# A change to a kernel

A Trainium2 kernel in raw Bass. Each change is traced through the code before it is run; then its result is given, and at the end why.

## The inputs

From the reference program:

~~~python
kernel_name = 'mk_seq_postln_d4_jaxref_r8_6eb67b'
~~~

The reference program's inputs, by name, type and shape:

~~~text
L0_attn_x: float32 [16, 256, 128]
L0_attn_Wq: float32 [128, 128]
L0_attn_bq: float32 [128]
L0_attn_Wk: float32 [128, 128]
L0_attn_bk: float32 [128]
L0_attn_Wv: float32 [128, 128]
L0_attn_bv: float32 [128]
L0_attn_Wo: float32 [128, 128]
L0_attn_bo: float32 [128]
L0_ffn_router_w: float32 [128, 8]
L0_ffn_w1: float32 [8, 128, 512]
L0_ffn_b1: float32 [8, 512]
L0_ffn_w2: float32 [8, 512, 128]
L0_ffn_b2: float32 [8, 128]
L1_attn_W: float32 [384, 128]
L1_attn_b: float32 [384]
L1_ffn_W_r: float32 [128, 128]
L1_ffn_W_k: float32 [128, 128]
L1_ffn_W_v: float32 [128, 128]
L1_ffn_mu_r: float32 [128]
L1_ffn_mu_k: float32 [128]
L2_attn_Wq: float32 [128, 128]
L2_attn_Wk: float32 [128, 128]
L2_attn_Wv: float32 [128, 128]
L2_attn_Wo: float32 [128, 128]
L2_ffn_W_r: float32 [128, 128]
L2_ffn_W_k: float32 [128, 128]
L2_ffn_W_v: float32 [128, 128]
L2_ffn_mu_r: float32 [128]
L2_ffn_mu_k: float32 [128]
L3_attn_W_q: float32 [128, 64]
L3_attn_W_k: float32 [128, 64]
L3_attn_W_v: float32 [128, 64]
L3_attn_W_o: float32 [64, 128]
L3_ffn_gate_w: float32 [16, 128]
L3_ffn_w1: float32 [16, 128, 512]
L3_ffn_w2: float32 [16, 512, 128]
~~~

## The kernel

This version passes the check below. Parts that the changes do not touch are left out, as marked.

~~~python
from contextlib import ExitStack
import numpy as np
import concourse.bass as bass
from concourse import mybir
P = 128
D = 128
SEQS = 16
S = 256
TILES = SEQS * S // P
HEADS = 16
DH = D // HEADS
SLOTS = 4
EPS = 1e-5
E0 = 8
# ... lines 15 to 19 left out
E3 = 16
CAP3 = 320
# ... lines 22 to 25 left out
U32 = mybir.dt.uint32
ALU = mybir.AluOpType
ACT = mybir.ActivationFunctionType
AX = mybir.AxisListType
# ... lines 30 to 35 left out
        self.n, self.slot, self.least, self.turn = n, slot, least, turn
    def back(self, k):
        return self.n - (k if isinstance(self.n, int) else min(k, self.least))
def sweep(eng, lags, step, n=SEQS, lead=0):
    def peeled(s):
        step(lambda k: Seq(s - k, (s - k) % SLOTS, s - k, (s - k) // SLOTS) if 0 <= s - k < n else None)
    first = lags - 1 + lead
    full = n - first
    for s in range(first):
        peeled(s)
    with eng.Fori(0, full // SLOTS) as i:
        for c in range(SLOTS):
            s0 = first + c
            step(lambda k: Seq(SLOTS * i + (s0 - k), (s0 - k) % SLOTS, s0 - k,
                               i + (s0 - k) // SLOTS))
    for s in range(first + full // SLOTS * SLOTS, n + lags - 1):
        peeled(s)
def behind(at, k):
    return lambda i: at(i + k)
def wait(eng, sem, n):
    if isinstance(n, int) and n <= 0:
        return
    eng.wait_ge(sem, n)
def wait_apart(eng, sem, n, passed):
    wait(eng, sem, n)
    eng.sem_inc(passed, 1)
def post_norm_stack(nc, x, mats, cols, rows, router0, pack0,
                    w_l3, wo_l3, gate, pack3, out):
    with ExitStack() as ctx:
        def sb(name, shape, dt=F32, at=ctx):
            return at.enter_context(nc.sbuf_tensor(name, shape, dt))
        def sem(name):
            return ctx.enter_context(nc.semaphore(name))
        xg = sb("xg", [P, TILES, D])
# ... lines 70 to 73 left out
        ident = sb("ident", [P, P])
# ... lines 75 to 81 left out
        xs = [sb(f"xs{i}", [P, 2, D]) for i in range(SLOTS)]
        xt = [sb(f"xt{i}", [P, 1 + S]) for i in range(SLOTS)]
        res = [sb(f"res{i}", [P, 2, D]) for i in range(SLOTS)]
        st = [sb(f"st{i}", [P, 2, 6]) for i in range(SLOTS)]
        mv = [sb(f"mv{i}", [P, 2, 2]) for i in range(SLOTS)]
# ... lines 87 to 92 stand in the diff
        rw0 = sb("rw0", [P, E0])
        rw3 = sb("rw3", [P, E3])
        wl = sb("wl", [P, 3, LD])
        wo = sb("wo", [P, D])
        iota_e = sb("iota_e", [P, EM])
        iota_g = sb("iota_g", [P, NG])
        base0 = sb("base0", [P, 2, E0])
        base3 = sb("base3", [P, 2, E3])
        dump = sb("dump", [P, TILES])
        upto16 = sb("upto16", [P, P], BF16)
        ones16 = sb("ones16", [P, P], BF16)
        zt = sb("zt", [P, CAP3])
        STACK, MAX_AT = 48, 96
        ks = [sb(f"ks{i}", [MAX_AT + 3, HEADS, S], BF16) for i in range(SLOTS)]
        va = [sb(f"va{i}", [P, 2, HEADS, 32]) for i in range(SLOTS)]
        with ExitStack() as mem:
            qs = [sb(f"qs{i}", [MAX_AT + 3, HEADS, S], BF16, mem) for i in range(SLOTS)]
            ex = [sb(f"ex{i}", [P, 4, S], F32, mem) for i in range(2)]
            qk = [sb(f"qk{i}", [P, 2, S], F32, mem) for i in range(2)]
            rem = [sb(f"rem{i}", [P, 2, S], F32, mem) for i in range(2)]
# ... lines 113 to 125 left out
        p0 = psum("p0", [P, 512])
        p1 = psum("p1", [P, 512])
# ... lines 128 to 130 left out
        passed = sem("passed")
# ... lines 132 to 134 left out
        x_in = sem("x_in")
# ... lines 136 to 140 left out
        res_sb = sem("res_sb")
# ... lines 142 to 145 left out
        ln_x = sem("ln_x")
# ... lines 147 to 149 left out
        qk_sb = sem("qk_sb")
        v_sb = sem("v_sb")
# ... lines 152 to 161 left out
        mt_sb = sem("mt_sb")
# ... lines 163 to 172 left out
        ont_sb = sem("ont_sb")
        y_ps = sem("y_ps")
        xb_sb = sem("xb_sb")
# ... lines 176 to 181 stand in the diff
            return wm[:, MATS.index(name), :]
# ... lines 183 to 211 left out
        def norm_apply(dve, q, done):
            dve.wait_ge(ln_rs, done + q.n + 1)
            for t in range(2):
                nc.vector.tensor_scalar(xg[:, bass.ds(2 * q.n + t, 1), :], res[q.slot][:, t:t + 1, :],
                                        mv[q.slot][:, t, 0:1], rstd[q.slot][:, t, :],
                                        ALU.subtract, ALU.mult).then_inc(ln_x, 1)
# ... lines 218 to 224 stand in the diff
                if (q := at(3)):
                    sp.wait_ge(mt_sb, a + q.n + 1)
# ... lines 227 to 232 stand in the diff
                                 parts[q.slot % 2][:, :, :, :].rearrange("p t i k -> p (t i) k")).then_inc(to_scr, 16)
                    wait_apart(sp, to_scr, 16 * (a + q.n + 1), passed)
                    wait_apart(sp, ts_ps, 16 * (a + q.back(3)), passed)
                    sp.wait_ge(qs_zero, SLOTS * (1 if a == 0 else 2))
                    for first, n_rows in ((0, 24), (24, 16), (40, 8)):
# ... lines 238 to 240 left out
                        sp.dma_start(ks[q.slot][first:first + n_rows, :, :].rearrange("r h k -> r (h k)"),
# ... lines 242 to 248 stand in the diff
                pe.wait_ge(mrows[q.slot], 32 * (a // SLOTS + q.turn + 1))
# ... lines 250 to 296 left out
            def between(at, j, u):
# ... lines 298 to 325 left out
                if (j, u) == (2, 0) and (q := at(0)):
                    if at(2):
                        pe.wait_ge(mt_sb, a + at(2).n + 1)
                    for t in range(2):
# ... lines 330 to 337 stand in the diff
                        if at(4):
                            pe.wait_ge(res_sb, n_of(layer) + at(4).n + 1)
                        if at(0):
                            pe.wait_ge(v_sb, 2 * (a + at(0).n + 1))
                            pe.wait_ge(qk_sb, 2 * (a + at(0).n + 1))
# ... lines 343 to 351 left out
            def step(at):
                for j in range(8):
                    for u in range(2):
                        if (q := at(2) if j >= T0 else at(3)):
                            scores_t(q, (j - T0) % 8, u)
                        if (q := at(1) if j >= M0 else at(2)):
                            scores_m(q, (j - M0) % 8, u)
# ... lines 359 to 368 stand in the diff
                for u in range(2):
                    act.wait_ge(ts_ps, 16 * (a + q.n) + 2 * j + u + 1)
                    nc.scalar.activation(ex[j % 2][:, 2 * u:2 * u + 2, lo:S],
                                         pt[:, u, :].rearrange("p (b k) -> p b k", k=S)[:, :, lo:S],
                                         ACT.Exp).then_inc(e_sb, 1)
            def step(at):
                for j in range(8):
# ... lines 376 to 389 left out
                    if j == 2 and (q := at(0)):
                        act.wait_ge(qk_sb, 2 * (a + q.n + 1))
                        wait(act, to_scr, 16 * (a + q.back(1)))
                        nc.scalar.copy(parts[q.slot % 2][:, 0, :, :], qk[q.slot % 2][:, :, :]).then_inc(part1, 1)
                    if j == 3 and (q := at(0)):
                        act.wait_ge(rest1, a + q.n + 1)
                        nc.scalar.copy(parts[q.slot % 2][:, 1, :, :], rem[q.slot % 2][:, :, :]).then_inc(part2, 1)
                    if j == 7 and (q := at(3)):
# ... lines 398 to 405 stand in the diff
                    wait(dve, m_parts, 4 * (a + q.back(1)))
                hi = P if causal and qt == 0 else S
# ... lines 408 to 427 left out
            def step(at):
                for j in range(8):
# ... lines 430 to 471 left out
                    if j == 6 and (q := at(3)):
                        dve.wait_ge(ot_ps, a + q.n + 1)
                        for t, bank in ((0, p0), (1, p1)):
# ... lines 475 to 481 left out
                            else:
                                nc.vector.reciprocal(r.unsqueeze(2), o[:, :, DH:DH + 1]).then_inc(o_rc2, 1)
                        for t, bank in ((0, p0), (1, p1)):
                            dve.wait_ge(o_rc2, 2 * (a + q.n) + t + 1)
                            o = bank[:, :].rearrange("p (h d) -> p h d", d=32)
                            nc.vector.tensor_tensor(on[q.slot % 2][:, t, :].rearrange("p (h d) -> p h d", h=HEADS),
# ... lines 488 to 500 stand in the diff
                    nc.gpsimd.tensor_tensor(rem[s][:, :, :], qk[s][:, :, :], parts[s][:, 0, :, :],
                                            ALU.subtract).then_inc(rest1, 1)
# ... lines 503 to 505 left out
                if layer == 0 and (q := at(3)):
                    pool.wait_ge(x_in, 16)
                    pool.wait_ge(rows_sb, len(ROWS))
                    wait(pool, res_sb, q.back(3))
                    for t in range(2):
# ... lines 511 to 517 stand in the diff
            v1 = [sb(f"v1_{i}", [P, 2, D], F32, mem) for i in range(2)]
# ... lines 519 to 527 left out
        def single_tensor(pe, g, n):
# ... lines 529 to 693 left out
            def step(at):
                at = behind(at, 1)
                if (q := at(1)):
                    s = q.slot % 2
                    pool.wait_ge(kr_sb, a + q.n + 1)
                    wait(pool, vf_ps, a + q.back(1))
                    nc.gpsimd.tensor_tensor(ka[s][:, :], kr[s][:, :], kr[s][:, :], ALU.mult).then_inc(ka_sb, 1)
                if (q := at(2)):
                    norm_rstd(pool, q, n)
            sweep(pool, 5, step)
        def norm_pool(pool, n, lags, lag):
            def step(at):
                if (q := at(lag)):
                    norm_rstd(pool, q, n)
# ... lines 708 to 854 left out
        def load_x_routed(sp, g, n, before, each):
            def step(at):
                if (q := at(0)):
                    wait_apart(sp, scattered[q.slot], before // SLOTS + each * q.turn, passed)
                    load_x(sp, q, g, n)
            sweep(sp, 3, step)
        def load_x_only(sp, lags, g, n):
            def step(at):
                if (q := at(0)):
                    load_x(sp, q, g, n)
            sweep(sp, lags, step)
        lg = [sb(f"lg{i}", [P, 2, EM]) for i in range(2)]
        top = [sb(f"top{i}", [P, 2, 8]) for i in range(2)]
        topi = [sb(f"topi{i}", [P, 2, 8], U32) for i in range(2)]
        topf = [sb(f"topf{i}", [P, 2, 8]) for i in range(2)]
        oh = [sb(f"oh{i}", [P, 2, 2, EM]) for i in range(2)]
        sel = [sb(f"sel{i}", [P, 2, EM], BF16) for i in range(SLOTS)]
        seen = [sb(f"seen{i}", [P, EM], BF16) for i in range(SLOTS)]
        rank = [sb(f"rank{i}", [P, 2, EM]) for i in range(2)]
        pick = [sb(f"pick{i}", [P, 2, 2, EM]) for i in range(2)]
        pl = [sb(f"pl{i}", [P, 4, 2]) for i in range(2)]
        gap = [sb(f"gap{i}", [P, 2, EM]) for i in range(2)]
        eg = [sb(f"eg{i}", [P, 2, EM]) for i in range(2)]
        place = [sb(f"place{i}", [P, 2, 2], U32) for i in range(SLOTS)]
        places = sb("places", [P, TILES, 2], U32)
        weight = sb("weight", [P, TILES, 2])
        xs0 = nc.dram_tensor("sorted0", (E0 * ROOM0 + 8 * S, D), F32).ap()
        ys0 = nc.dram_tensor("result0", (NG * S, D), F32).ap()
        xs3 = nc.dram_tensor("sorted3", (E3 * CAP3 + SEQS * S, D), F32).ap()
        ys3 = nc.dram_tensor("result3", (E3 * CAP3, D), F32).ap()
        DUMP = E3 * CAP3
        lg_ps, lg_sb, seen_sb, top_sb, topi_sb, topf_sb = (sem(s) for s in (
            "lg_ps", "lg_sb", "seen_sb", "top_sb", "topi_sb", "topf_sb"))
        oh_sb, sel_sb, rank_ps, rank_sb, pick_sb, pl_sb = (sem(s) for s in (
            "oh_sb", "sel_sb", "rank_ps", "rank_sb", "pick_sb", "pl_sb"))
        gap_sb, eg_sb, wt_sb, place_sb, zeroed = (sem(s) for s in (
            "gap_sb", "eg_sb", "wt_sb", "place_sb", "zeroed"))
        scattered = [sem(f"scattered{i}") for i in range(SLOTS)]
        def route_tensor(pe, a, g, E, rw):
            def step(at):
                if (q := at(0)):
# ... lines 896 to 911 stand in the diff
                    for t in range(2):
                        last = pe.matmul(p1[:, t * E:t * E + E], xt[q.slot][:, 1 + t * P:1 + t * P + P], rw[:, :],
                                         start=True, stop=True)
                    last.then_inc(lg_ps, 1)
            sweep(pe, 3, step)
        def route_scalar(act, a, g, E):
            def step(at):
# ... lines 919 to 1047 stand in the diff
        up_i = sb("up_i", [P, E0], I32)
        grp_i = sb("grp_i", [P, E0], I32)
        grp = sb("grp", [P, E0])
# ... lines 1051 to 1191 left out
            def step(at):
                if (q := at(1)):
                    wait(act, yt_ps, a + q.back(1))
                    for c in range(FC):
                        act.wait_ge(he_ps, 4 * (a + q.n) + c + 1)
                        nc.scalar.activation(he[q.slot % 2][:, c, 0:T], hb[c][:, 0:T], ACT.Gelu_apprx_tanh,
                                             bias=we[q.slot][:, B1_AT + c:B1_AT + c + 1] if biased else zero_col[:, :]
                                             ).then_inc(he_sb, 1)
# ... lines 1200 to 1224 left out
        part = [sb(f"part{i}", [P, 2, D]) for i in range(2)]
# ... lines 1226 to 1230 left out
            def step(at):
                if (q := at(3)):
                    norm_rstd(pool, q, n)
                if (q := at(1)):
                    pool.wait_ge(row_at, a + q.n + 1)
                    wait_apart(pool, res_sb, n + q.back(3), passed)
                    for t in range(2):
                        for i in range(choices):
                            pool.indirect_dma_start(
                                out=yr[q.slot][:, t, i, :], out_offset=None, in_=rows,
                                in_offset=bass.IndirectOffsetOnAxis(ap=at_row[q.slot][:, t, i:i + 1], axis=0)
                            ).then_inc(gathered[q.slot], 16)
# ... lines 1243 to 1273 left out
            def step(at):
                if (q := at(4)):
                    sp.wait_ge(ln_x, 2 * (n + q.n + 1))
                    sp.dma_start(out[bass.ds(2 * q.n, 2)].rearrange("t p d -> p t d"),
                                 xg[:, bass.ds(2 * q.n, 2), :]).then_inc(out_done, 16)
            sweep(sp, 5, step)
            sp.wait_ge(out_done, 16 * SEQS)
        N = SEQS
# ... lines 1282 to 1284 left out
        def _(sp):
# ... lines 1286 to 1295 left out
            sp.dma_start(xs3[0:E3 * CAP3, :].rearrange("n d -> (n d)").rearrange("(e p k) -> p e k", p=P, e=E3),
# ... lines 1297 to 1312 stand in the diff
        def _(pe):
            pe.wait_ge(w_in, W_IN)
            pe.wait_ge(consts, CONSTS)
# ... lines 1316 to 1343 stand in the diff
            for i in range(SLOTS):
# ... lines 1345 to 1349 left out
            nc.vector.tensor_scalar(omu[:, :], cv[:, COLS.index("mr1"):COLS.index("mr1") + 4], -1.0, 1.0,
                                    ALU.mult, ALU.add).then_inc(consts_v, 1)
            dve.wait_ge(rows_ps, 1)
            for i in range(len(ROWS)):
                nc.vector.tensor_copy(rowb[:, i, :], po0[:, i * D:i * D + D]).then_inc(rows_sb, 1)
# ... lines 1355 to 1369 stand in the diff
            experts_vector(dve, NG, CAP3, E3, False)
            gather_vector(dve, N, 7 * N, 1, 64 * N)
        @block.gpsimd
        def _(pool):
# ... lines 1374 to 1391 left out
            g.iota(iota_e[:, :], [[1, EM]], base=0, channel_multiplier=0, **ig).then_inc(consts, 1)
            g.iota(iota_g[:, :], [[1, NG]], base=0, channel_multiplier=0, **ig).then_inc(consts, 1)
# ... lines 1394 to 1405 stand in the diff
            gather_pool(pool, N, 7 * N, 1, ys3, 16 * (NG + E3), 64 * N)
_INS = ["x", "mats", "cols", "rows", "router0", "pack0", "w_l3", "wo_l3", "gate", "pack3"]
# ... lines 1408 to 1454 left out
~~~

## The check

Each version is built for the chip and then run in the instruction-level simulator with its race detector on. The run must end, and the outputs must be finite and agree with the reference within bounds. A version can fail by a data race, a semaphore race, a deadlock, NaN or inf, wrong values, a read of memory that it has not written, or a refusal by the build. The simulator fills memory that was never written with NaN and refuses most reads of bytes that still belong to an earlier tile. The race detector takes semaphore waits and drains, with what follows from them, as order. Queue order serves between TensorE's matmuls and transposes, except in the row-tile case below; on another engine it does not order a compute instruction's write after an earlier compute instruction's read, whatever the distance. It also counts as data races, when nothing orders them, two engines on one PSUM bank and 32-partition quadrant, reads included; two matmuls from different row tiles of one tiling mode into one bank and quadrant; and two Pool instructions in which different Q7 cores both read or both write the same 16 partitions, the cores being counted from each operand's start partition. A wait on an engine's compute instruction covers its earlier compute instructions. Most reads of SBUF or PSUM bytes last written under another tensor's name are refused, padding included.

## Change 1, to the kernel above

~~~diff
--- before.py
+++ after.py
@@ -87,6 +87,8 @@
         ve = [sb(f"ve{i}", [P, 2, 1]) for i in range(SLOTS)]
         rstd = [sb(f"rstd{i}", [P, 2, 1]) for i in range(SLOTS)]
         zero_col = sb("zero_col", [P, 1])
+        xr = [sb(f"xr{i}", [P, 2, D]) for i in range(SLOTS)]
+        xrt = [sb(f"xrt{i}", [P, S]) for i in range(2)]
         EM = max(E0, E3)
         NG = GROUPS0 + 1
         LD = 64
@@ -176,6 +178,8 @@
         W_IN = 16 * 8
         CONSTS = 11
         cleared = sem("cleared")
+        xr_loaded = [sem(f"xr_loaded{i}") for i in range(SLOTS)]
+        xrt_ps, xrt_sb = sem("xrt_ps"), sem("xrt_sb")
         qs_zero = sem("qs_zero")
         SPLITS = 16 * 6
         def mat(name):
@@ -218,7 +222,7 @@
         M0 = 1
         T0 = 4
         V0 = T0 + 1
-        def heads_sync(sp, a, g, n):
+        def heads_sync(sp, a, g, n, routed):
             def step(at):
                 if (q := at(0)):
                     load_x(sp, q, g, n)
@@ -227,6 +231,10 @@
                     for t in range(2):
                         sp.dma_start(qs[q.slot][MAX_AT:MAX_AT + 3, :, t * P:t * P + P],
                                      mt[q.slot % 2][STACK * t:STACK * t + STACK, :]).then_inc(mrows[q.slot], 16)
+                if routed and (q := at(5)):
+                    sp.wait_ge(ln_x, 2 * (n + q.n + 1))
+                    wait_apart(sp, scattered[q.slot], 64 * q.turn, passed)
+                    sp.dma_start(xr[q.slot][:, :, :], xg[:, bass.ds(2 * q.n, 2), :]).then_inc(xr_loaded[q.slot], 16)
                 if (q := at(1)):
                     sp.wait_ge(part3, a + q.n + 1)
                     sp.dma_start(scr[q.slot].rearrange("t i p k -> p (t i) k"),
@@ -242,7 +250,7 @@
                                      src.unsqueeze(0).to_broadcast([n_rows // DH, DH, HEADS * S])
                                      ).then_inc(stacked[q.slot], 16)
             sweep(sp, 6, step)
-        def heads_tensor(pe, a, g, causal, layer):
+        def heads_tensor(pe, a, g, causal, layer, routed):
             def scores_t(q, j, u):
                 b, kt = j // 2, j % 2
                 pe.wait_ge(stacked[q.slot], SPLITS * (a // SLOTS + q.turn + 1))
@@ -330,8 +338,39 @@
                         last = pe.matmul(p0[:, t * P:t * P + P], xt[q.slot][:, 1 + t * P:1 + t * P + P],
                                          mat(f"v{layer}"), start=True, stop=True)
                     last.then_inc(v_ps, 1)
+                if routed and (j, u) == (3, 0) and (q := at(5)):
+                    if at(0):
+                        pe.wait_ge(v_sb, 2 * (a + at(0).n + 1))
+                    elif at(2):
+                        pe.wait_ge(mt_sb, a + at(2).n + 1)
+                    if at(4):
+                        pe.wait_ge(ont_sb, a + at(4).n + 1)
+                    pe.wait_ge(xr_loaded[q.slot], 16 * (q.turn + 1))
+                    for t in range(2):
+                        last = pe.transpose(p0[:, t * P:t * P + P], xr[q.slot][:, t, :], ident[:, :])
+                    last.then_inc(xrt_ps, 1)
+                if routed and (j, u) == (4, 1):
+                    if (q := at(6)):
+                        if at(5):
+                            pe.wait_ge(xrt_sb, at(5).n + 1)
+                        ranks_tensor(pe, q, 0, E0, p0[:, S:S + 2 * E0])
+                    if (q := at(5)):
+                        pe.wait_ge(xrt_sb, q.n + 1)
+                        if at(0):
+                            pe.wait_ge(qk_sb, 2 * (a + at(0).n + 1))
+                        if at(4):
+                            pe.wait_ge(res_sb, n_of(layer) + at(4).n + 1)
+                        for t in range(2):
+                            last = pe.matmul(p1[:, t * E0:t * E0 + E0], xrt[q.slot % 2][:, t * P:t * P + P],
+                                             rw0[:, :], start=True, stop=True)
+                        last.then_inc(lg_ps, 1)
                 if j == 6 and (q := at(3)):
                     if u == 0:
+                        if routed and at(6):
+                            pe.wait_ge(rank_sb, at(6).n + 1)
+                        if routed and at(5):
+                            pe.wait_ge(xrt_sb, at(5).n + 1)
+                            pe.wait_ge(lg_sb, at(5).n + 1)
                         pe.wait_ge(o_sb, a + q.n + 1)
                         if at(2):
                             pe.wait_ge(mt_sb, a + at(2).n + 1)
@@ -359,10 +398,10 @@
                         between(at, j, u)
                     if (q := at(2) if j >= V0 else at(3)):
                         times_v(q, (j - V0) % 8)
-            sweep(pe, 5, step)
+            sweep(pe, 7 if routed else 5, step)
         def n_of(layer):
             return 0 if layer == 0 else 4 * SEQS
-        def heads_scalar(act, a, g, causal):
+        def heads_scalar(act, a, g, causal, routed):
             def exps(q, j):
                 wait(act, pv_ps, 8 * (a + q.n) + j - 1)
                 lo = P if causal and j % 2 else 0
@@ -398,8 +437,14 @@
                         act.wait_ge(ont_ps, a + q.n + 1)
                         wait(act, y_ps, a + q.back(1))
                         nc.scalar.copy(ont[q.slot % 2][:, :], p0[:, 0:S]).then_inc(ont_sb, 1)
-            sweep(act, 5, step)
-        def heads_vector(dve, a, n, causal, layer):
+                    if routed and j == 3 and (q := at(5)):
+                        act.wait_ge(xrt_ps, q.n + 1)
+                        wait(act, lg_ps, q.back(1))
+                        nc.scalar.copy(xrt[q.slot % 2][:, :], p0[:, 0:S]).then_inc(xrt_sb, 1)
+                    if routed and j == 4 and (q := at(6)):
+                        exp_gaps(act, q, 0, E0)
+            sweep(act, 7 if routed else 5, step)
+        def heads_vector(dve, a, n, causal, layer, routed):
             def row_max(q, j):
                 b, qt = j // 2, j % 2
                 if j == 0:
@@ -488,13 +533,25 @@
                                                     o[:, :, 0:DH],
                                                     rc[q.slot % 2][:, t, :].unsqueeze(2).to_broadcast([P, HEADS, DH]),
                                                     ALU.mult).then_inc(o_nrm, 1)
-            sweep(dve, 5, step)
-        def heads_pool(pool, a, n, layer):
+                    if routed:
+                        if j >= 5 and (q := at(5)):
+                            choose(dve, q, 0, E0, 2, j - 5)
+                        if j < 3 and (q := at(6)):
+                            choose(dve, q, 0, E0, 2, j + 3)
+                        if j >= 3 and (q := at(6)):
+                            put(dve, q, 0, E0, 2, base0, p0[:, S:S + 2 * E0], j - 3)
+                        if j < 2 and (q := at(7)):
+                            put(dve, q, 0, E0, 2, base0, p0[:, S:S + 2 * E0], j + 5)
+            sweep(dve, 8 if routed else 5, step)
+        def heads_pool(pool, a, n, layer, routed):
             for i in range(SLOTS):
                 nc.gpsimd.memset(qs[i][0:MAX_AT, :, :], 0.0).then_inc(qs_zero, 1)
             def step(at):
                 if (q := at(4)):
                     norm_rstd(pool, q, n)
+                if routed and (q := at(7)):
+                    wait_apart(pool, place_sb, q.n + 1, passed)
+                    scatter(pool, q, 0, xr, xs0)
                 if (q := at(0)):
                     s = q.slot % 2
                     pool.wait_ge(part1, a + q.n + 1)
@@ -511,7 +568,9 @@
                         ins = nc.gpsimd.tensor_tensor(xb[q.slot][:, t:t + 1, :], xg[:, bass.ds(2 * q.n + t, 1), :],
                                                       row("bo0").unsqueeze(1), ALU.add)
                     ins.then_inc(xb_sb, 1)
-            sweep(pool, 5, step)
+                if routed and (q := at(7)):
+                    scatter(pool, q, 1, xr, xs0)
+            sweep(pool, 8 if routed else 5, step)
         pt0, pt1, pm0, pm1, po0, po1 = (b[:, i, :] for b in (pt, pm, po) for i in range(2))
         with ExitStack() as mem:
             kq = [sb(f"kq{i}", [P, 2, S], F32, mem) for i in range(2)]
@@ -896,16 +955,7 @@
                     wait(pe, xt_sb, g + q.n)
                     transpose_x(pe, q, g)
                 if (q := at(1)):
-                    pe.wait_ge(sel_sb, a + q.n + 1)
-                    pe.wait_ge(seen_sb, a // SEQS + a + q.n + 1)
-                    wait(pe, rank_sb, a + q.n)
-                    s = sel[q.slot]
-                    pe.matmul(pt0[:, 0:E], upto16[:, :], s[:, 0, 0:E], start=True, stop=False)
-                    pe.matmul(pt0[:, 0:E], ones16[:, :], seen[q.slot][:, 0:E], start=False, stop=True)
-                    pe.matmul(pt0[:, E:2 * E], upto16[:, :], s[:, 1, 0:E], start=True, stop=False)
-                    pe.matmul(pt0[:, E:2 * E], ones16[:, :], s[:, 0, 0:E], start=False, stop=False)
-                    pe.matmul(pt0[:, E:2 * E], ones16[:, :], seen[q.slot][:, 0:E], start=False,
-                              stop=True).then_inc(rank_ps, 1)
+                    ranks_tensor(pe, q, a, E, pt0)
                 if (q := at(0)):
                     pe.wait_ge(xt_sb, g + q.n + 1)
                     wait(pe, lg_sb, a + q.n)
@@ -919,129 +969,165 @@
                 if (q := at(0)):
                     copy_xt(act, q, g)
                 if (q := at(1)):
-                    s = q.slot % 2
-                    act.wait_ge(gap_sb, 2 * (a + q.n + 1))
-                    nc.scalar.activation(eg[s][:, :, 0:E], gap[s][:, :, 0:E], ACT.Exp).then_inc(eg_sb, 1)
+                    exp_gaps(act, q, a, E)
             sweep(act, 3, step)
+        def choose(dve, q, a, E, choices, part):
+            s, k = q.slot % 2, a + q.n
+            if part == 0:
+                dve.wait_ge(lg_ps, k + 1)
+                nc.vector.tensor_copy(lg[s][:, :, 0:E], p1[:, 0:2 * E].rearrange("p (t e) -> p t e", t=2)
+                                      ).then_inc(lg_sb, 1)
+            elif part == 1:
+                wait_apart(dve, lg_sb, k + 1, passed)
+                for t in range(2):
+                    nc.vector.max(top[s][:, t, :], lg[s][:, t, 0:E]).then_inc(top_sb, 1)
+            elif part == 2:
+                for t in range(2):
+                    wait_apart(dve, top_sb, 2 * k + 1 + t, passed)
+                    nc.vector.max_index(topi[s][:, t, :], top[s][:, t, :], lg[s][:, t, 0:E]).then_inc(topi_sb, 1)
+            elif part == 3:
+                dve.wait_ge(topi_sb, 2 * (k + 1))
+                nc.vector.tensor_copy(topf[s][:, :, :], topi[s][:, :, :]).then_inc(topf_sb, 1)
+            elif part == 4:
+                dve.wait_ge(topf_sb, k + 1)
+                for i in range(2):
+                    for t in range(2):
+                        nc.vector.tensor_scalar(oh[s][:, i, t, 0:E], iota_e[:, 0:E], topf[s][:, t, i:i + 1],
+                                                None, ALU.is_equal).then_inc(oh_sb, 1)
+            elif part == 5:
+                dve.wait_ge(oh_sb, 4 * (k + 1))
+                if choices == 2:
+                    nc.vector.tensor_tensor(sel[q.slot][:, :, 0:E], oh[s][:, 0, :, 0:E], oh[s][:, 1, :, 0:E],
+                                            ALU.add).then_inc(sel_sb, 1)
+                else:
+                    nc.vector.tensor_copy(sel[q.slot][:, :, 0:E], oh[s][:, 0, :, 0:E]).then_inc(sel_sb, 1)
+                wait(dve, eg_sb, k - 1)
+                for t in range(2):
+                    nc.vector.tensor_scalar(gap[s][:, t, 0:E], lg[s][:, t, 0:E], top[s][:, t, 0:1], None,
+                                            ALU.subtract).then_inc(gap_sb, 1)
+        def put(dve, q, a, E, choices, base, bank, part):
+            s, k = q.slot % 2, a + q.n
+            sd = a // SEQS + k
+            r = bank.rearrange("p (t e) -> p t e", t=2)
+            both = pl[s][:, 0:2, :].rearrange("p a b -> p (a b)")
+            w0 = 5 * k if choices == 2 else 5 * SEQS + 7 * q.n
+            of_seq = bass.ds(2 * q.n, 2)
+            if part == 0:
+                dve.wait_ge(seen_sb, sd + 1)
+                dve.wait_ge(sel_sb, k + 1)
+                nc.vector.tensor_tensor(run[s][:, 0:E], seen[q.slot][:, 0:E], sel[q.slot][:, 0, 0:E],
+                                        ALU.add).then_inc(sel2_sb, 1)
+            elif part == 1:
+                dve.wait_ge(sel2_sb, k + 1)
+                nc.vector.tensor_tensor(seen[(q.slot + 1) % SLOTS][:, 0:E], run[s][:, 0:E],
+                                        sel[q.slot][:, 1, 0:E], ALU.add).then_inc(seen_sb, 1)
+            elif choices == 2:
+                e2 = sm[s][:, 0, :]
+                if part == 2:
+                    dve.wait_ge(rank_ps, k + 1)
+                    nc.vector.tensor_tensor(rank[s][:, :, 0:E], r, base[:, :, :], ALU.add).then_inc(rank_sb, 1)
+                    dve.wait_ge(eg_sb, k + 1)
+                    nc.vector.tensor_tensor(gs[s][:, :, 0:E], eg[s][:, :, 0:E], oh[s][:, 1, :, 0:E],
+                                            ALU.mult).then_inc(wt_sb, 1)
+                elif part == 3:
+                    dve.wait_ge(rank_sb, k + 1)
+                    for i in range(2):
+                        nc.vector.tensor_tensor(pick[s][:, i, :, 0:E], oh[s][:, i, :, 0:E], rank[s][:, :, 0:E],
+                                                ALU.mult).then_inc(pick_sb, 1)
+                    dve.wait_ge(wt_sb, w0 + 1)
+                    nc.vector.tensor_reduce(e2, gs[s][:, :, 0:E], AX.X, ALU.add).then_inc(wt_sb, 1)
+                elif part == 4:
+                    dve.wait_ge(pick_sb, 2 * (k + 1))
+                    nc.vector.tensor_reduce(both, pick[s][:, :, :, 0:E], AX.X, ALU.add).then_inc(pl_sb, 1)
+                    dve.wait_ge(wt_sb, w0 + 2)
+                    nc.vector.tensor_scalar(sm[s][:, 1, :], e2, 1.0, None, ALU.add).then_inc(wt_sb, 1)
+                elif part == 5:
+                    dve.wait_ge(pl_sb, k + 1)
+                    wait(dve, scattered[q.slot], 64 * q.turn)
+                    nc.vector.tensor_copy(place[q.slot][:, :, :], pl[s][:, 0:2, :]).then_inc(place_sb, 1)
+                    nc.vector.tensor_copy(places[:, of_seq, :].rearrange("p t c -> p c t"),
+                                          pl[s][:, 0:2, :]).then_inc(places_sb, 1)
+                    dve.wait_ge(wt_sb, w0 + 3)
+                    nc.vector.reciprocal(weight[:, of_seq, 0:1], sm[s][:, 1, :].unsqueeze(2)).then_inc(wt_sb, 1)
+                elif part == 6:
+                    dve.wait_ge(wt_sb, w0 + 4)
+                    nc.vector.tensor_tensor(weight[:, of_seq, 1:2], e2.unsqueeze(2), weight[:, of_seq, 0:1],
+                                            ALU.mult).then_inc(wt_sb, 1)
+            else:
+                keep, lost, all_e, inv_e = (sm[s][:, i, :] for i in range(4))
+                if part == 2:
+                    dve.wait_ge(rank_ps, k + 1)
+                    nc.vector.tensor_tensor(pick[s][:, 0, :, 0:E], oh[s][:, 0, :, 0:E], r,
+                                            ALU.mult).then_inc(rank_sb, 1)
+                    nc.vector.tensor_tensor(pick[s][:, 1, :, 0:E], oh[s][:, 0, :, 0:E], base[:, :, :],
+                                            ALU.mult).then_inc(pick_sb, 1)
+                    dve.wait_ge(eg_sb, k + 1)
+                    nc.vector.tensor_reduce(all_e, eg[s][:, :, 0:E], AX.X, ALU.add).then_inc(wt_sb, 1)
+                elif part == 3:
+                    dve.wait_ge(rank_sb, k + 1)
+                    dve.wait_ge(pick_sb, 2 * SEQS + q.n + 1)
+                    nc.vector.tensor_reduce(both, pick[s][:, :, :, 0:E], AX.X, ALU.add).then_inc(pl_sb, 1)
+                    dve.wait_ge(wt_sb, w0 + 1)
+                    nc.vector.reciprocal(inv_e, all_e).then_inc(wt_sb, 1)
+                elif part == 4:
+                    dve.wait_ge(pl_sb, k + 1)
+                    nc.vector.tensor_scalar(keep, pl[s][:, 0, :], float(CAP3), None, ALU.is_le).then_inc(wt_sb, 1)
+                    nc.vector.scalar_tensor_tensor(pl[s][:, 2, :], pl[s][:, 0, :], float(CAP3), pl[s][:, 1, :],
+                                                   ALU.min, ALU.add).then_inc(wt_sb, 1)
+                elif part == 5:
+                    dve.wait_ge(wt_sb, w0 + 4)
+                    nc.vector.tensor_tensor(lost, pl[s][:, 2, :], dump[:, of_seq], ALU.subtract).then_inc(wt_sb, 1)
+                    nc.vector.tensor_copy(places[:, of_seq, 0:1], pl[s][:, 2, :].unsqueeze(2)).then_inc(places_sb, 1)
+                    nc.vector.tensor_tensor(weight[:, of_seq, 0:1], inv_e.unsqueeze(2), keep.unsqueeze(2),
+                                            ALU.mult).then_inc(wt_sb, 1)
+                elif part == 6:
+                    dve.wait_ge(wt_sb, w0 + 6)
+                    nc.vector.tensor_tensor(pl[s][:, 3, :], lost, keep, ALU.mult).then_inc(wt_sb, 1)
+                elif part == 7:
+                    dve.wait_ge(wt_sb, w0 + 7)
+                    wait(dve, scattered[q.slot], 64 * (SEQS // SLOTS) + 32 * q.turn)
+                    nc.vector.tensor_tensor(place[q.slot][:, 0, :], pl[s][:, 3, :], dump[:, of_seq],
+                                            ALU.add).then_inc(place_sb, 1)
+        def count_from_zero():
+            nc.vector.memset(seen[0][:, :], 0.0).then_inc(seen_sb, 1)
         def route_vector(dve, a, E, choices, base):
-            nc.vector.memset(seen[0][:, :], 0.0).then_inc(seen_sb, 1)
-            def step(at):
-                if (q := at(0)):
-                    s, k = q.slot % 2, a + q.n
-                    dve.wait_ge(lg_ps, k + 1)
-                    nc.vector.tensor_copy(lg[s][:, :, 0:E], p1[:, 0:2 * E].rearrange("p (t e) -> p t e", t=2)
-                                          ).then_inc(lg_sb, 1)
-                    wait_apart(dve, lg_sb, k + 1, passed)
-                    for t in range(2):
-                        nc.vector.max(top[s][:, t, :], lg[s][:, t, 0:E]).then_inc(top_sb, 1)
-                    for t in range(2):
-                        wait_apart(dve, top_sb, 2 * k + 1 + t, passed)
-                        nc.vector.max_index(topi[s][:, t, :], top[s][:, t, :], lg[s][:, t, 0:E]).then_inc(topi_sb, 1)
-                    dve.wait_ge(topi_sb, 2 * (k + 1))
-                    nc.vector.tensor_copy(topf[s][:, :, :], topi[s][:, :, :]).then_inc(topf_sb, 1)
-                    dve.wait_ge(topf_sb, k + 1)
-                    for i in range(2):
-                        for t in range(2):
-                            nc.vector.tensor_scalar(oh[s][:, i, t, 0:E], iota_e[:, 0:E], topf[s][:, t, i:i + 1],
-                                                    None, ALU.is_equal).then_inc(oh_sb, 1)
-                    dve.wait_ge(oh_sb, 4 * (k + 1))
-                    if choices == 2:
-                        nc.vector.tensor_tensor(sel[q.slot][:, :, 0:E], oh[s][:, 0, :, 0:E], oh[s][:, 1, :, 0:E],
-                                                ALU.add).then_inc(sel_sb, 1)
-                    else:
-                        nc.vector.tensor_copy(sel[q.slot][:, :, 0:E], oh[s][:, 0, :, 0:E]).then_inc(sel_sb, 1)
-                    wait(dve, eg_sb, k - 1)
-                    for t in range(2):
-                        nc.vector.tensor_scalar(gap[s][:, t, 0:E], lg[s][:, t, 0:E], top[s][:, t, 0:1], None,
-                                                ALU.subtract).then_inc(gap_sb, 1)
-                    dve.wait_ge(gap_sb, 2 * (k + 1))
-                if (q := at(1)):
-                    s, k = q.slot % 2, a + q.n
-                    sd = a // SEQS + k
-                    nxt = (q.slot + 1) % SLOTS
-                    dve.wait_ge(seen_sb, sd + 1)
-                    nc.vector.tensor_tensor(rank[s][:, 0, 0:E], seen[q.slot][:, 0:E], sel[q.slot][:, 0, 0:E],
-                                            ALU.add).then_inc(sel2_sb, 1)
-                    dve.wait_ge(sel2_sb, k + 1)
-                    nc.vector.tensor_tensor(seen[nxt][:, 0:E], rank[s][:, 0, 0:E], sel[q.slot][:, 1, 0:E],
-                                            ALU.add).then_inc(seen_sb, 1)
-                    dve.wait_ge(seen_sb, sd + 2)
-                    dve.wait_ge(rank_ps, k + 1)
-                    r = pt0[:, 0:2 * E].rearrange("p (t e) -> p t e", t=2)
-                    if choices == 2:
-                        nc.vector.tensor_tensor(rank[s][:, :, 0:E], r, base[:, :, :], ALU.add).then_inc(rank_sb, 1)
-                        dve.wait_ge(rank_sb, k + 1)
-                        for i in range(2):
-                            nc.vector.tensor_tensor(pick[s][:, i, :, 0:E], oh[s][:, i, :, 0:E], rank[s][:, :, 0:E],
-                                                    ALU.mult).then_inc(pick_sb, 1)
-                        dve.wait_ge(pick_sb, 2 * (k + 1))
-                        nc.vector.tensor_reduce(pl[s][:, 0:2, :].rearrange("p a b -> p (a b)"),
-                                                pick[s][:, :, :, 0:E], AX.X, ALU.add).then_inc(pl_sb, 1)
-                        dve.wait_ge(pl_sb, k + 1)
-                        wait(dve, scattered[q.slot], 64 * q.turn)
-                        nc.vector.tensor_copy(place[q.slot][:, :, :], pl[s][:, 0:2, :]).then_inc(place_sb, 1)
-                        nc.vector.tensor_copy(places[:, bass.ds(2 * q.n, 2), :].rearrange("p t c -> p c t"),
-                                              pl[s][:, 0:2, :]).then_inc(places_sb, 1)
-                        dve.wait_ge(eg_sb, k + 1)
-                        e2 = sm[s][:, 0, :]
-                        nc.vector.tensor_tensor(gs[s][:, :, 0:E], eg[s][:, :, 0:E], oh[s][:, 1, :, 0:E],
-                                                ALU.mult).then_inc(wt_sb, 1)
-                        dve.wait_ge(wt_sb, 5 * q.n + 1)
-                        nc.vector.tensor_reduce(e2, gs[s][:, :, 0:E], AX.X, ALU.add).then_inc(wt_sb, 1)
-                        dve.wait_ge(wt_sb, 5 * q.n + 2)
-                        nc.vector.tensor_scalar(sm[s][:, 1, :], e2, 1.0, None, ALU.add).then_inc(wt_sb, 1)
-                        dve.wait_ge(wt_sb, 5 * q.n + 3)
-                        nc.vector.reciprocal(weight[:, bass.ds(2 * q.n, 2), 0:1],
-                                             sm[s][:, 1, :].unsqueeze(2)).then_inc(wt_sb, 1)
-                        dve.wait_ge(wt_sb, 5 * q.n + 4)
-                        nc.vector.tensor_tensor(weight[:, bass.ds(2 * q.n, 2), 1:2], e2.unsqueeze(2),
-                                                weight[:, bass.ds(2 * q.n, 2), 0:1], ALU.mult).then_inc(wt_sb, 1)
-                    else:
-                        w0 = 5 * SEQS + 7 * q.n
-                        nc.vector.tensor_tensor(pick[s][:, 0, :, 0:E], oh[s][:, 0, :, 0:E], r,
-                                                ALU.mult).then_inc(rank_sb, 1)
-                        nc.vector.tensor_tensor(pick[s][:, 1, :, 0:E], oh[s][:, 0, :, 0:E], base[:, :, :],
-                                                ALU.mult).then_inc(pick_sb, 1)
-                        dve.wait_ge(rank_sb, k + 1)
-                        dve.wait_ge(pick_sb, 2 * SEQS + q.n + 1)
-                        nc.vector.tensor_reduce(pl[s][:, 0:2, :].rearrange("p a b -> p (a b)"),
-                                                pick[s][:, :, :, 0:E], AX.X, ALU.add).then_inc(pl_sb, 1)
-                        dve.wait_ge(pl_sb, k + 1)
-                        keep, lost = sm[s][:, 0, :], sm[s][:, 1, :]
-                        nc.vector.tensor_scalar(keep, pl[s][:, 0, :], float(CAP3), None, ALU.is_le).then_inc(wt_sb, 1)
-                        nc.vector.scalar_tensor_tensor(pl[s][:, 2, :], pl[s][:, 0, :], float(CAP3), pl[s][:, 1, :],
-                                                       ALU.min, ALU.add).then_inc(wt_sb, 1)
-                        dve.wait_ge(wt_sb, w0 + 2)
-                        nc.vector.tensor_copy(places[:, bass.ds(2 * q.n, 2), 0:1],
-                                              pl[s][:, 2, :].unsqueeze(2)).then_inc(places_sb, 1)
-                        nc.vector.tensor_tensor(lost, pl[s][:, 2, :], dump[:, bass.ds(2 * q.n, 2)],
-                                                ALU.subtract).then_inc(wt_sb, 1)
-                        dve.wait_ge(wt_sb, w0 + 3)
-                        nc.vector.tensor_tensor(pl[s][:, 3, :], lost, keep, ALU.mult).then_inc(wt_sb, 1)
-                        dve.wait_ge(wt_sb, w0 + 4)
-                        dve.wait_ge(scattered[q.slot], 64 * (SEQS // SLOTS) + 32 * q.turn)
-                        nc.vector.tensor_tensor(place[q.slot][:, 0, :], pl[s][:, 3, :], dump[:, bass.ds(2 * q.n, 2)],
-                                                ALU.add).then_inc(place_sb, 1)
-                        dve.wait_ge(eg_sb, k + 1)
-                        nc.vector.tensor_reduce(sm[s][:, 2, :], eg[s][:, :, 0:E], AX.X, ALU.add).then_inc(wt_sb, 1)
-                        dve.wait_ge(wt_sb, w0 + 5)
-                        nc.vector.reciprocal(sm[s][:, 3, :], sm[s][:, 2, :]).then_inc(wt_sb, 1)
-                        dve.wait_ge(wt_sb, w0 + 6)
-                        nc.vector.tensor_tensor(weight[:, bass.ds(2 * q.n, 2), 0:1], sm[s][:, 3, :].unsqueeze(2),
-                                                keep.unsqueeze(2), ALU.mult).then_inc(wt_sb, 1)
+            count_from_zero()
+            def step(at):
+                for part in range(8):
+                    if (q := at(0)):
+                        choose(dve, q, a, E, choices, part)
+                    if (q := at(1)):
+                        put(dve, q, a, E, choices, base, pt0[:, 0:2 * E], part)
             sweep(dve, 3, step)
+        def ranks_tensor(pe, q, a, E, bank):
+            pe.wait_ge(sel_sb, a + q.n + 1)
+            pe.wait_ge(seen_sb, a // SEQS + a + q.n + 1)
+            wait(pe, rank_sb, a + q.n)
+            s, before = sel[q.slot], seen[q.slot][:, 0:E]
+            pe.matmul(bank[:, 0:E], upto16[:, :], s[:, 0, 0:E], start=True, stop=False)
+            pe.matmul(bank[:, 0:E], ones16[:, :], before, start=False, stop=True)
+            pe.matmul(bank[:, E:2 * E], upto16[:, :], s[:, 1, 0:E], start=True, stop=False)
+            pe.matmul(bank[:, E:2 * E], ones16[:, :], s[:, 0, 0:E], start=False, stop=False)
+            pe.matmul(bank[:, E:2 * E], ones16[:, :], before, start=False, stop=True).then_inc(rank_ps, 1)
+        def exp_gaps(act, q, a, E):
+            s = q.slot % 2
+            act.wait_ge(gap_sb, 2 * (a + q.n + 1))
+            nc.scalar.activation(eg[s][:, :, 0:E], gap[s][:, :, 0:E], ACT.Exp).then_inc(eg_sb, 1)
+        def scatter(pool, q, i, rows_of, rows):
+            for t in range(2):
+                pool.indirect_dma_start(
+                    out=rows, out_offset=bass.IndirectOffsetOnAxis(ap=place[q.slot][:, i, t:t + 1], axis=0),
+                    in_=rows_of[q.slot][:, t, :], in_offset=None).then_inc(scattered[q.slot], 16)
         sm = [sb(f"sm{i}", [P, 4, 2]) for i in range(2)]
         gs = [sb(f"gs{i}", [P, 2, EM]) for i in range(2)]
+        run = [sb(f"run{i}", [P, EM]) for i in range(2)]
         sel2_sb, places_sb = sem("sel2_sb"), sem("places_sb")
         def route_pool(pool, a, choices, rows):
             def step(at):
                 if (q := at(2)):
                     wait_apart(pool, place_sb, a + q.n + 1, passed)
                     for i in range(choices):
-                        for t in range(2):
-                            pool.indirect_dma_start(
-                                out=rows, out_offset=bass.IndirectOffsetOnAxis(ap=place[q.slot][:, i, t:t + 1], axis=0),
-                                in_=xs[q.slot][:, t, :], in_offset=None).then_inc(scattered[q.slot], 16)
+                        scatter(pool, q, i, xs, rows)
             sweep(pool, 3, step)
         count_f = sb("count_f", [P, E0])
         count_i = sb("count_i", [P, E0], I32)
@@ -1297,16 +1383,15 @@
                          zt[:, :].unsqueeze(1).to_broadcast([P, E3, CAP3])).then_inc(zeroed, 16)
             sp.dma_start(xs0[E0 * ROOM0:E0 * ROOM0 + 8 * S, :].rearrange("(e p r) d -> p e (r d)", p=P, e=8),
                          zt[:, 0:2 * D].unsqueeze(1).to_broadcast([P, 8, 2 * D])).then_inc(zeroed, 16)
-            heads_sync(sp, 0, 0, 0)
-            load_x_routed(sp, N, N, 0, 64)
+            heads_sync(sp, 0, 0, 0, True)
             list_sync(sp)
             experts_sync(sp, 0, True)
-            load_x_only(sp, 4, 2 * N, 2 * N)
-            load_x_only(sp, 4, 3 * N, 3 * N)
-            heads_sync(sp, N, 4 * N, 4 * N)
-            load_x_only(sp, 4, 5 * N, 5 * N)
-            load_x_only(sp, 4, 6 * N, 6 * N)
-            load_x_routed(sp, 7 * N, 7 * N, 64 * N, 32)
+            load_x_only(sp, 4, N, 2 * N)
+            load_x_only(sp, 4, 2 * N, 3 * N)
+            heads_sync(sp, N, 3 * N, 4 * N, False)
+            load_x_only(sp, 4, 4 * N, 5 * N)
+            load_x_only(sp, 4, 5 * N, 6 * N)
+            load_x_routed(sp, 6 * N, 7 * N, 64 * N, 32)
             experts_sync(sp, NG, False)
             store_out(sp, 7 * N)
         @block.tensor
@@ -1316,28 +1401,26 @@
             pe.wait_ge(consts_v, CONSTS_V)
             pe.matmul(po0[:, 0:3 * D], ones[0:1, :], row1[:, :], start=True, stop=True).then_inc(rows_ps, 1)
             pe.wait_ge(rows_sb, len(ROWS))
-            heads_tensor(pe, 0, 0, False, 0)
-            route_tensor(pe, 0, N, E0, rw0)
+            heads_tensor(pe, 0, 0, False, 0, True)
             list_tensor(pe)
             experts_tensor(pe, 0, S, NG)
-            single_tensor(pe, 2 * N, 2 * N)
-            mixing_tensor(pe, 0, 3 * N, 1)
-            heads_tensor(pe, N, 4 * N, True, 2)
-            mixing_tensor(pe, N, 5 * N, 2)
-            linear_tensor(pe, 6 * N, 6 * N)
-            route_tensor(pe, N, 7 * N, E3, rw3)
+            single_tensor(pe, N, 2 * N)
+            mixing_tensor(pe, 0, 2 * N, 1)
+            heads_tensor(pe, N, 3 * N, True, 2, False)
+            mixing_tensor(pe, N, 4 * N, 2)
+            linear_tensor(pe, 5 * N, 6 * N)
+            route_tensor(pe, N, 6 * N, E3, rw3)
             experts_tensor(pe, NG, CAP3, E3)
         @block.scalar
         def _(act):
-            heads_scalar(act, 0, 0, False)
-            route_scalar(act, 0, N, E0)
+            heads_scalar(act, 0, 0, False, True)
             experts_scalar(act, 0, S, NG, True)
-            single_scalar(act, 2 * N)
-            mixing_scalar(act, 0, 3 * N, 1)
-            heads_scalar(act, N, 4 * N, True)
-            mixing_scalar(act, N, 5 * N, 2)
-            linear_scalar(act, 6 * N)
-            route_scalar(act, N, 7 * N, E3)
+            single_scalar(act, N)
+            mixing_scalar(act, 0, 2 * N, 1)
+            heads_scalar(act, N, 3 * N, True, False)
+            mixing_scalar(act, N, 4 * N, 2)
+            linear_scalar(act, 5 * N)
+            route_scalar(act, N, 6 * N, E3)
             experts_scalar(act, NG, CAP3, E3, False)
         @block.vector
         def _(dve):
@@ -1355,15 +1438,15 @@
             dve.wait_ge(rows_sb, len(ROWS))
             dve.wait_ge(consts_v, CONSTS_V)
             dve.wait_ge(x_in, 16)
-            heads_vector(dve, 0, 0, False, 0)
-            route_vector(dve, 0, E0, 2, base0)
+            count_from_zero()
+            heads_vector(dve, 0, 0, False, 0, True)
             list_vector(dve)
             experts_vector(dve, 0, S, NG, True)
             gather_vector(dve, 0, N, 2, 0)
             single_vector(dve, 2 * N)
-            mixing_vector(dve, 0, 3 * N, 3 * N, 1)
-            heads_vector(dve, N, 4 * N, True, 2)
-            mixing_vector(dve, N, 5 * N, 5 * N, 2)
+            mixing_vector(dve, 0, 2 * N, 3 * N, 1)
+            heads_vector(dve, N, 4 * N, True, 2, False)
+            mixing_vector(dve, N, 4 * N, 5 * N, 2)
             linear_vector(dve, 6 * N)
             dve.wait_ge(wt_sb, 5 * N)
             route_vector(dve, N, E3, 1, base3)
@@ -1394,12 +1477,11 @@
             g.iota(dump[:, :], [[P, TILES]], base=DUMP, channel_multiplier=1, **ig).then_inc(consts, 1)
             g.iota(base0[:, :, :], [[0, 2], [ROOM0, E0]], base=-1, channel_multiplier=0, **ig).then_inc(consts, 1)
             g.iota(base3[:, :, :], [[0, 2], [CAP3, E3]], base=-1, channel_multiplier=0, **ig).then_inc(consts, 1)
-            heads_pool(pool, 0, 0, 0)
-            route_pool(pool, 0, 2, xs0)
+            heads_pool(pool, 0, 0, 0, True)
             gather_pool(pool, 0, N, 2, ys0, 16 * NG, 0)
             norm_pool(pool, 2 * N, 6, 4)
             mixing_pool(pool, 0, 3 * N)
-            heads_pool(pool, N, 4 * N, 2)
+            heads_pool(pool, N, 4 * N, 2, False)
             mixing_pool(pool, N, 5 * N)
             norm_pool(pool, 6 * N, 5, 3)
             route_pool(pool, N, 1, xs3)
~~~

### Trace

1. The hunks in order.
 - Allocations: `xr` (4 x 1024 B per partition) and `xrt` (2 x 1024 B), both before `ks`. Semaphores: `xr_loaded[0..3]`, `xrt_ps`, `xrt_sb`.
 - `heads_sync`: at lag 5, xg goes to `xr`.
 - `heads_tensor`: xr transposes into `p0[:, 0:256]` at (3,0), ranks into `p0[:, 256:272]` and logits into `p1[:, 0:16]` at (4,1), new waits at j 6, 7 lags.
 - `heads_scalar`: the `xrt` copy at j 3, `exp_gaps` at j 4.
 - `heads_vector`: `choose` and `put` spread over lags 5 to 7, 8 lags.
 - `heads_pool`: `scatter` at lag 7.
 - Route helpers split out of `route_*`; `run` added; `count_from_zero` split off.
 - Block calls: the first route phase is removed and every later g drops by N.

2. Sweeps. DVE with 8 lags has first = 7 and full = 9, so the loop runs 2 trips (s = 7..14) and peels 15..22. Sequence 15 at lag 7 is s = 22, so it is covered. PE with 7 lags has first = 6 and full = 10, loops over 6..13 and peels 14..21. SP with 6 lags reaches lag 5 at s = 20. Slots, (s0-k)%4, stay static inside the loop. These close.

3. Does `wt_sb` still count right? With two choices, parts 2, 3, 4 give 5k+1..5k+3 at step q+6. Parts 5 and 6 give 5k+4 and 5k+5 at step q+7, j 0 and 1. The next sequence's part 2 comes at j 5. The order agrees with `w0 = 5 * k`. With one choice the increments are all_e 1, inv_e 2, keep and min 3 and 4, lost 5, weight 6, pl3 7. Part 7 waits for w0+7, which matches.

4. Removed waits. `dve.wait_ge(seen_sb, sd + 2)` and `dve.wait_ge(gap_sb, ...)` are gone. For q = 15, part 6 waits on `wt_sb` w0+4, whose instruction follows the seen write, so it covers that write. `gap[s]` is rewritten only after `wait(dve, eg_sb, k - 1)`, which stands for the exp of k-2. Both are closed.

5. Scatter counts. Each slot gets 4 sequences x 4 DMAs x 16 = 256. `load_x_routed(sp, 6 * N, 7 * N, 64 * N, 32)` starts from 64*16//4 = 256. SP reloads `xr[q.slot]` only after `64 * q.turn`, so sequence 4 waits for 64, the scatters of sequence 0. That closes the reuse of `xr`.

6. Load indices. Uses of x: heads 0, single N, mixing 2N, heads 3N, mixing 4N, linear 5N, route 6N. The SP, PE and ACT calls agree, and `mixing_vector` takes g = 2N and 4N with n = 3N and 5N. Nothing is off by a phase.

7. PSUM p0. At (3,0) PE waits for v_sb or mt_sb, and for `ont_sb` of lag 4. In a middle trip, j 6 waits for `rank_sb`, `xrt_sb` and `lg_sb`. At s = 19 lag 3 is absent, so j 6 does not run and `rank_sb` of sequence 13 is not waited for there. At s = 20 the (3,0) transposes of sequence 15 wait only for `xr_loaded[3]`, because lags 0, 2 and 4 are all absent. That leads back to `ln_x` of sequence 15 at DVE step 19. DVE reads `p0[:, S:S + 2 * E0]` for sequence 13 at step 19, j 5. Whether the `norm_apply` call comes after that read stands in left-out lines. PSUM collisions go by bank and quadrant, so this stays an open risk.

8. p1. Before logits of sequence 15 at s = 20, `ranks_tensor` for 14 waits for `sel_sb` 15, which follows DVE's lg read of 14. This is ordered.

9. Where do the routing buffers live? `qs`, `ex`, `qk` and `rem` are entered in `with ExitStack() as mem`. That block has ended by `p0 = psum(...)`, which stands one level further out. A later `with ExitStack() as mem` holds `kq` and `v1`. Only afterwards, at the outer level, come `lg`, `top`, `topi`, `oh`, `sel`, `seen`, `rank`, `pick`, `place`, `sm`, `gs` and the new `run`. Leaving a context frees its tensors, so these names can take the bytes of `qs[0]` onward.

10. Is that reuse real? Constants that must outlive heads (`iota_e`, `base0`, `dump`, `zt`) are allocated before the `mem` block. `heads_pool` zeroes `qs` again for the second attention, and SP waits for `SLOTS * (1 if a == 0 else 2)`. Both fit a `qs` region overwritten between the two phases. The change likewise places `xr` and `xrt` before the block, but no hunk moves `lg` through `weight`, nor `sm` and `gs`.

11. Sizes. One `qs` tensor is 16*256*2 = 8192 B per partition. `lg` takes 256 B, `top`, `topi` and `topf` 128 B each, `oh` 512, `sel` 256, and `seen` 4*32. `seen[0]` therefore lies about 1.4 KB past the start of that list, before any padding. Unless left-out outer allocations (113 to 125, 183 to 211, 519 to 854) exceed the freed 48 KiB and more, it falls inside `qs` or its neighbours.

12. Consequence. In the version before, routing came after heads had ended. Now DVE runs `count_from_zero()` before `heads_vector`: `nc.vector.memset(seen[0][:, :], 0.0)`. Pool runs `nc.gpsimd.memset(qs[i][0:MAX_AT, :, :], 0.0)` at the start of `heads_pool`. DVE's printed waits before it are `rows_ps`, `rows_sb`, `consts_v` and `x_in`; none is `qs_zero`. Pool's memset has no wait of its own. Two engines thus write partitions 0..95 of the same bytes unordered.

13. Could something else come first? Later `choose` writes of `lg` at step 5 and of `oh` at step 6 would also collide with `qs` rows read by PE matmuls, giving wrong values or a read under another name. The two memsets are much earlier and unordered on every schedule.

14. Space. Growth is 4096 + 2048 + 128 = 6272 B; the total cannot be formed from the printed lines.

15. Weighing. The shared bytes between routing buffers and attention buffers rank first, met at the opening memsets. The p0 read at step 19 against the transposes at step 20 ranks second, also a race. The forecast is a data race, with uncertainty left by the unseen allocations.

Verdict before the run: it fails with a data race (chance of passing: 22 in 100).

### Result

The version failed with a data race.

~~~text
RaceCondition: Single-core race (core 0)
WRITE(seen0) without proper synchronization with prior op WRITE(qs0) which is Pool instruction #32, but this WRITE is only synchronized with Pool instructions through #31.
Prior Instruction I-18115 :  PL Memset out=[dt.bfloat16@qs0_set:[[4096, 96], [1, 4096]]] mode=Const constant=0  update:S[qs_zero]++1
Current Instruction I-12148 : DVE Memset wait:S[x_in]>=16 out=[dt.uint32@seen0_set:[[8, 128], [1, 8]]] mode=Const constant=0  update:S[seen_sb]++1
~~~

## Trying a fix

Steps 9 to 13 found this fault. The message names DVE's `seen0` memset, I-12148, against Pool's `qs0` memset, I-18115, instruction #32; DVE is synchronized only through #31. The repair gives every routing buffer now live during heads bytes outside `mem`; a wait would not protect `seen0`.

~~~diff
--- before.py
+++ after.py
@@ -105,4 +105,22 @@
         ones16 = sb("ones16", [P, P], BF16)
         zt = sb("zt", [P, CAP3])
+        lg = [sb(f"lg{i}", [P, 2, EM]) for i in range(2)]
+        top = [sb(f"top{i}", [P, 2, 8]) for i in range(2)]
+        topi = [sb(f"topi{i}", [P, 2, 8], U32) for i in range(2)]
+        topf = [sb(f"topf{i}", [P, 2, 8]) for i in range(2)]
+        oh = [sb(f"oh{i}", [P, 2, 2, EM]) for i in range(2)]
+        sel = [sb(f"sel{i}", [P, 2, EM], BF16) for i in range(SLOTS)]
+        seen = [sb(f"seen{i}", [P, EM], BF16) for i in range(SLOTS)]
+        rank = [sb(f"rank{i}", [P, 2, EM]) for i in range(2)]
+        pick = [sb(f"pick{i}", [P, 2, 2, EM]) for i in range(2)]
+        pl = [sb(f"pl{i}", [P, 4, 2]) for i in range(2)]
+        gap = [sb(f"gap{i}", [P, 2, EM]) for i in range(2)]
+        eg = [sb(f"eg{i}", [P, 2, EM]) for i in range(2)]
+        place = [sb(f"place{i}", [P, 2, 2], U32) for i in range(SLOTS)]
+        places = sb("places", [P, TILES, 2], U32)
+        weight = sb("weight", [P, TILES, 2])
+        sm = [sb(f"sm{i}", [P, 4, 2]) for i in range(2)]
+        gs = [sb(f"gs{i}", [P, 2, EM]) for i in range(2)]
+        run = [sb(f"run{i}", [P, EM]) for i in range(2)]
         STACK, MAX_AT = 48, 96
         ks = [sb(f"ks{i}", [MAX_AT + 3, HEADS, S], BF16) for i in range(SLOTS)]
@@ -923,19 +941,4 @@
                     load_x(sp, q, g, n)
             sweep(sp, lags, step)
-        lg = [sb(f"lg{i}", [P, 2, EM]) for i in range(2)]
-        top = [sb(f"top{i}", [P, 2, 8]) for i in range(2)]
-        topi = [sb(f"topi{i}", [P, 2, 8], U32) for i in range(2)]
-        topf = [sb(f"topf{i}", [P, 2, 8]) for i in range(2)]
-        oh = [sb(f"oh{i}", [P, 2, 2, EM]) for i in range(2)]
-        sel = [sb(f"sel{i}", [P, 2, EM], BF16) for i in range(SLOTS)]
-        seen = [sb(f"seen{i}", [P, EM], BF16) for i in range(SLOTS)]
-        rank = [sb(f"rank{i}", [P, 2, EM]) for i in range(2)]
-        pick = [sb(f"pick{i}", [P, 2, 2, EM]) for i in range(2)]
-        pl = [sb(f"pl{i}", [P, 4, 2]) for i in range(2)]
-        gap = [sb(f"gap{i}", [P, 2, EM]) for i in range(2)]
-        eg = [sb(f"eg{i}", [P, 2, EM]) for i in range(2)]
-        place = [sb(f"place{i}", [P, 2, 2], U32) for i in range(SLOTS)]
-        places = sb("places", [P, TILES, 2], U32)
-        weight = sb("weight", [P, TILES, 2])
         xs0 = nc.dram_tensor("sorted0", (E0 * ROOM0 + 8 * S, D), F32).ap()
         ys0 = nc.dram_tensor("result0", (NG * S, D), F32).ap()
@@ -1119,7 +1122,4 @@
                     out=rows, out_offset=bass.IndirectOffsetOnAxis(ap=place[q.slot][:, i, t:t + 1], axis=0),
                     in_=rows_of[q.slot][:, t, :], in_offset=None).then_inc(scattered[q.slot], 16)
-        sm = [sb(f"sm{i}", [P, 4, 2]) for i in range(2)]
-        gs = [sb(f"gs{i}", [P, 2, EM]) for i in range(2)]
-        run = [sb(f"run{i}", [P, EM]) for i in range(2)]
         sel2_sb, places_sb = sem("sel2_sb"), sem("places_sb")
         def route_pool(pool, a, choices, rows):
~~~

Allocated before `mem`, the routing buffers stay live beside `qs`, so the two memsets no longer share bytes. The peak during attention rises by 3904 B per partition before padding, while the full total rests on left-out lines. The race just mended may hide the `p0` read at step 19 against the transposes at step 20, or a phase-boundary race. A pass is slightly more likely than not. Chance of passing: 56 in 100.

The patched version failed with a data race.

~~~text
PsumBankConflict: PSUM bank conflict (core 0): PE WRITE(p0) and the earlier DVE READ(p0) both use PSUM bank 0, partitions 0-31, and nothing orders them: the earlier instruction is DVE instruction #936 and engine PE is only synchronized with DVE instructions through #930. Two engines may not access one 2048-byte PSUM bank within the same 32-partition quadrant at the same time, reads included and whether or not their bytes overlap (here partitions 0-127 on DVE and 0-127 on PE): the bank is one single-ported RAM per partition and the hardware does not arbitrate. On trn2 the NEFF runs to completion and NRT reports TRAINIUM_NC_ERROR_TYPE_PSUM_COLLISION (NRT_EXEC_COMPLETED_WITH_ERR, code 1004), a colliding read can return corrupted data and a colliding Activation or DVE write is mostly dropped; measured for every pairing of a PE write, an Activation read or write and a DVE read or write in one block, clean across quadrants and across banks. Order the two with a semaphore wait, or put them on different banks. (neuron-cc's scheduler fences such pairs, in a pass concourse does not run; Tile s
~~~

### A second try, on top of the first

The first fault is gone; another it hid shows. The message, cut at its end, sets a PE write of `p0` against DVE read #936, with PE synchronized through #930. This fits step 7. If DVE #930 sets `sel_sb` for sequence 13, two gap writes, `run`, `seen` and the `lg` copy precede #936, its rank read. At step 20 PE transposes sequence 15 at (3,0). `ranks_tensor` would wait for that read only at (4,1); lag 3 is absent at step 19, so j 6 supplied no wait. The added transpose branch set it off. A `rank_sb` count of `at(6).n` before the transposes covers the preceding sequence. Sequence 15's final read likewise lacks a printed wait before `list_tensor`; `rank_sb` at N closes that exit too.

~~~diff
--- before.py
+++ after.py
@@ -364,4 +364,6 @@
                     if at(4):
                         pe.wait_ge(ont_sb, a + at(4).n + 1)
+                    if at(6):
+                        wait(pe, rank_sb, at(6).n)
                     pe.wait_ge(xr_loaded[q.slot], 16 * (q.turn + 1))
                     for t in range(2):
@@ -1403,4 +1405,5 @@
             pe.wait_ge(rows_sb, len(ROWS))
             heads_tensor(pe, 0, 0, False, 0, True)
+            pe.wait_ge(rank_sb, N)
             list_tensor(pe)
             experts_tensor(pe, 0, S, NG)
~~~

At step 20 the new wait asks for `rank_sb` 14, which the read of sequence 13 supplies at step 19, so it closes the conflict without a cycle. Earlier steps ask only for already scheduled counts. The exit wait asks for 16, reached by sequence 15 at step 21. SBUF use stays the same. Another race at the moved phase boundary, involving left-out expert or list lines, remains possible, but passing is more likely. Chance of passing: 71 in 100.

The patched version passed the check.

The pass confirms that the moved buffers and the added order remove both reported conflicts; the patched version was not run on a chip. The patch cures the fault and keeps the phases merged. It gives up 3904 B shared with `qs` and its neighbours, and PE must wait for the last rank read before `list_tensor`. That exit wait rests on left-out `list_tensor` lines and no run tested it alone, so its need is not proven.

## Why change 1 failed

Writes by two engines to shared bytes need an order between them; the first message states this. In the passing kernel the memset of `seen[0]` stood at the head of `route_vector`, after `heads_vector`. By the lag structure, the `ln_rs` wait in `norm_apply` then stood for Pool's `norm_rstd`, which comes after its `qs` memsets, and the attention had finished with `qs`. The call of `norm_apply` and the increment of `ln_rs` stand in left-out lines, so this order is inferred.

The Trainium skill's architecture page also calls unsynchronised access to the same memory a real hazard. The named pair writes zeros on both sides. The same aliasing, however, lets `choose` and `put` store values into attention buffers still in use, so a chip would likely get wrong results (not run).

The second fault falls under another rule, in the second message: two engines may not be on one PSUM bank in the same quadrant at once, reads included, even at disjoint bytes. The rank columns begin at `S`, beyond the columns of the transposes, and that gives no protection.

The trace in hindsight. The forecast was right. Steps 9 to 12 decided it: the closed `mem` block, the early `count_from_zero()` and the missing order between the memsets. Those steps hold. Recounted: `seen[0]` starts 1408 B into the list, and the printed freed tensors total 49152 B, which is 48 KiB.

Step 11 rested on left-out allocations. The first result settles it, since `seen0` does overlap `qs0`.

Step 7 also rested on left-out lines, the place of the `norm_apply` call, and ranked as the second risk. The first try left it unguarded, and its run reported a DVE read of `p0` against a PE write. The instruction distance fits the read for sequence 13 at step 19, and the patched version, which waits for `rank_sb` 14 before the transposes at step 20, passed.

To carry over. When a change overlaps two phases that used to run in turn, check whether the buffers of the later phase were allocated after a closed allocation scope of the earlier one, and compare every access of each moved buffer, from its first write on, with every engine that uses the freed tensors. Then check the peeled last steps: a wait that sits under a lag's condition vanishes when that lag runs out, and the PSUM reads it covered need some other order before another engine's next access to that bank and quadrant.
